# Rescheduling of the top MLP stages, with new PSUM bank placement for layers 2 and 3 and reordered TensorE and ScalarE work

A Trainium2 kernel in raw Bass, reviewed for correctness before it was run.

## The reference

~~~python
import numpy as np
import jax
import jax.numpy as jnp
def _softmax(x, axis=-1):
    return jax.nn.softmax(x, axis=axis)
def _gelu(x):
    return jax.nn.gelu(x, approximate=True)
def _silu(x):
    return jax.nn.silu(x)
def _sigmoid(x):
    return jax.nn.sigmoid(x)
def _layernorm(x, axis=-1, eps=1e-05):
    m = jnp.mean(x, axis=axis, keepdims=True)
    v = jnp.var(x, axis=axis, keepdims=True)
    return (x - m) / jnp.sqrt(v + eps)
def _scatter_add(tgt, idx, src, axis=0):
    return tgt.at[idx].add(src)
def _segment_sum(src, seg, n):
    return jax.ops.segment_sum(src, seg, n)
kernel_name = 'mk_dlrm_tower_d1_rec_r8_f54a12'
def setup_inputs(seed: int=0):
    np.random.seed(seed)
    _w = jnp.asarray
    def _rec_inputs():
        import jax
        import jax.numpy as jnp
        _tk = jax.random.key(seed)
        ids = jnp.stack([jax.random.randint(jax.random.fold_in(_tk, 200 + f), (2048,), 0, v, jnp.int32) for f, v in enumerate([12500, 125000, 1000, 1250, 1000, 1000, 12500, 12500, 12500, 1000, 1250, 1000, 1000, 1000, 1250, 12500, 1000, 12500, 1250, 125000, 125000, 1250, 1000, 1000, 1250, 1250])], axis=1)
        tbl_0 = 0.05 * jax.random.normal(jax.random.fold_in(_tk, 500 + 0), (12500, 64), jnp.float32)
        tbl_1 = 0.05 * jax.random.normal(jax.random.fold_in(_tk, 500 + 1), (125000, 64), jnp.float32)
        tbl_2 = 0.05 * jax.random.normal(jax.random.fold_in(_tk, 500 + 2), (1000, 64), jnp.float32)
        tbl_3 = 0.05 * jax.random.normal(jax.random.fold_in(_tk, 500 + 3), (1250, 64), jnp.float32)
        tbl_4 = 0.05 * jax.random.normal(jax.random.fold_in(_tk, 500 + 4), (1000, 64), jnp.float32)
        tbl_5 = 0.05 * jax.random.normal(jax.random.fold_in(_tk, 500 + 5), (1000, 64), jnp.float32)
        tbl_6 = 0.05 * jax.random.normal(jax.random.fold_in(_tk, 500 + 6), (12500, 64), jnp.float32)
        tbl_7 = 0.05 * jax.random.normal(jax.random.fold_in(_tk, 500 + 7), (12500, 64), jnp.float32)
        tbl_8 = 0.05 * jax.random.normal(jax.random.fold_in(_tk, 500 + 8), (12500, 64), jnp.float32)
        tbl_9 = 0.05 * jax.random.normal(jax.random.fold_in(_tk, 500 + 9), (1000, 64), jnp.float32)
        tbl_10 = 0.05 * jax.random.normal(jax.random.fold_in(_tk, 500 + 10), (1250, 64), jnp.float32)
        tbl_11 = 0.05 * jax.random.normal(jax.random.fold_in(_tk, 500 + 11), (1000, 64), jnp.float32)
        tbl_12 = 0.05 * jax.random.normal(jax.random.fold_in(_tk, 500 + 12), (1000, 64), jnp.float32)
        tbl_13 = 0.05 * jax.random.normal(jax.random.fold_in(_tk, 500 + 13), (1000, 64), jnp.float32)
        tbl_14 = 0.05 * jax.random.normal(jax.random.fold_in(_tk, 500 + 14), (1250, 64), jnp.float32)
        tbl_15 = 0.05 * jax.random.normal(jax.random.fold_in(_tk, 500 + 15), (12500, 64), jnp.float32)
        tbl_16 = 0.05 * jax.random.normal(jax.random.fold_in(_tk, 500 + 16), (1000, 64), jnp.float32)
        tbl_17 = 0.05 * jax.random.normal(jax.random.fold_in(_tk, 500 + 17), (12500, 64), jnp.float32)
        tbl_18 = 0.05 * jax.random.normal(jax.random.fold_in(_tk, 500 + 18), (1250, 64), jnp.float32)
        tbl_19 = 0.05 * jax.random.normal(jax.random.fold_in(_tk, 500 + 19), (125000, 64), jnp.float32)
        tbl_20 = 0.05 * jax.random.normal(jax.random.fold_in(_tk, 500 + 20), (125000, 64), jnp.float32)
        tbl_21 = 0.05 * jax.random.normal(jax.random.fold_in(_tk, 500 + 21), (1250, 64), jnp.float32)
        tbl_22 = 0.05 * jax.random.normal(jax.random.fold_in(_tk, 500 + 22), (1000, 64), jnp.float32)
        tbl_23 = 0.05 * jax.random.normal(jax.random.fold_in(_tk, 500 + 23), (1000, 64), jnp.float32)
        tbl_24 = 0.05 * jax.random.normal(jax.random.fold_in(_tk, 500 + 24), (1250, 64), jnp.float32)
        tbl_25 = 0.05 * jax.random.normal(jax.random.fold_in(_tk, 500 + 25), (1250, 64), jnp.float32)
        _rk = jax.random.fold_in(_tk, 7)
        r_dense_t = 7.22013e-05 + 1.00017 * jax.random.normal(jax.random.fold_in(_rk, 101), (2048, 256), jnp.float32)
        W_top1 = 0.0360844 * jax.random.normal(jax.random.fold_in(_tk, 801), (768, 512), jnp.float32)
        W_top2 = 0.0441942 * jax.random.normal(jax.random.fold_in(_tk, 802), (512, 256), jnp.float32)
        W_top3 = 0.0625 * jax.random.normal(jax.random.fold_in(_tk, 803), (256, 1), jnp.float32)
        b_top1 = jnp.zeros((512,), jnp.float32)
        b_top2 = jnp.zeros((256,), jnp.float32)
        return (r_dense_t, ids, tbl_0, tbl_1, tbl_2, tbl_3, tbl_4, tbl_5, tbl_6, tbl_7, tbl_8, tbl_9, tbl_10, tbl_11, tbl_12, tbl_13, tbl_14, tbl_15, tbl_16, tbl_17, tbl_18, tbl_19, tbl_20, tbl_21, tbl_22, tbl_23, tbl_24, tbl_25, W_top1, b_top1, W_top2, b_top2, W_top3)
    r_dense_t, ids, tbl_0, tbl_1, tbl_2, tbl_3, tbl_4, tbl_5, tbl_6, tbl_7, tbl_8, tbl_9, tbl_10, tbl_11, tbl_12, tbl_13, tbl_14, tbl_15, tbl_16, tbl_17, tbl_18, tbl_19, tbl_20, tbl_21, tbl_22, tbl_23, tbl_24, tbl_25, W_top1, b_top1, W_top2, b_top2, W_top3 = _rec_inputs()
    def _L0_rec_setup():
        import jax, jax.numpy as jnp
        import numpy as np
        EPS = 1e-05
        NI = 33
        TRIL_I, TRIL_J = np.tril_indices(NI, k=-1)
        def layer_norm(x, g, b):
            m = jnp.mean(x, axis=-1, keepdims=True)
            v = jnp.mean(jnp.square(x - m), axis=-1, keepdims=True)
            return (x - m) * jax.lax.rsqrt(v + EPS) * g + b
        key = jax.random.key(seed)
        ks = jax.random.split(key, 8)
        B, D_DENSE, N_SP, D_SP = (4096, 256, 26, 64)
        E, PROJ, MAXD, NFLAT = (128, 32, 512, 528)
        dense_t = jax.random.normal(ks[0], (B, D_DENSE), dtype=jnp.float32)
        sparse_t = jax.random.normal(ks[1], (B, N_SP, D_SP), dtype=jnp.float32)
        Wd = jax.random.normal(ks[2], (E, D_DENSE), dtype=jnp.float32) / np.sqrt(D_DENSE)
        Ws = jax.random.normal(ks[3], (E, D_SP), dtype=jnp.float32) / np.sqrt(D_SP)
        Wsi = jax.random.normal(ks[4], (PROJ, N_SP), dtype=jnp.float32) / np.sqrt(N_SP)
        Wl = jax.random.normal(ks[5], (MAXD, NFLAT), dtype=jnp.float32) / np.sqrt(NFLAT)
        gd = jnp.ones((E,), jnp.float32)
        bd = jnp.zeros((E,), jnp.float32)
        gs = jnp.ones((E,), jnp.float32)
        bs = jnp.zeros((E,), jnp.float32)
        gsi = jnp.ones((PROJ,), jnp.float32)
        bsi = jnp.zeros((PROJ,), jnp.float32)
        gl = jnp.ones((MAXD,), jnp.float32)
        bl = jnp.zeros((MAXD,), jnp.float32)
        return {'dense_t': dense_t, 'sparse_t': sparse_t, 'Wd': Wd, 'gd': gd, 'bd': bd, 'Ws': Ws, 'gs': gs, 'bs': bs, 'Wsi': Wsi, 'gsi': gsi, 'bsi': bsi, 'Wl': Wl, 'gl': gl, 'bl': bl, 'dims_in_use': 384}
    _L0_rec_all = _L0_rec_setup()
    _L0_rec_in = {k: v for k, v in _L0_rec_all.items() if k in ('Wd', 'gd', 'bd', 'Ws', 'gs', 'bs', 'Wsi', 'gsi', 'bsi', 'Wl', 'gl', 'bl')}
    del _L0_rec_all
    return {'r_dense_t': r_dense_t, 'ids': ids, 'tbl_0': tbl_0, 'tbl_1': tbl_1, 'tbl_2': tbl_2, 'tbl_3': tbl_3, 'tbl_4': tbl_4, 'tbl_5': tbl_5, 'tbl_6': tbl_6, 'tbl_7': tbl_7, 'tbl_8': tbl_8, 'tbl_9': tbl_9, 'tbl_10': tbl_10, 'tbl_11': tbl_11, 'tbl_12': tbl_12, 'tbl_13': tbl_13, 'tbl_14': tbl_14, 'tbl_15': tbl_15, 'tbl_16': tbl_16, 'tbl_17': tbl_17, 'tbl_18': tbl_18, 'tbl_19': tbl_19, 'tbl_20': tbl_20, 'tbl_21': tbl_21, 'tbl_22': tbl_22, 'tbl_23': tbl_23, 'tbl_24': tbl_24, 'tbl_25': tbl_25, 'W_top1': W_top1, 'b_top1': b_top1, 'W_top2': W_top2, 'b_top2': b_top2, 'W_top3': W_top3, 'L0_rec_Wd': _L0_rec_in['Wd'], 'L0_rec_gd': _L0_rec_in['gd'], 'L0_rec_bd': _L0_rec_in['bd'], 'L0_rec_Ws': _L0_rec_in['Ws'], 'L0_rec_gs': _L0_rec_in['gs'], 'L0_rec_bs': _L0_rec_in['bs'], 'L0_rec_Wsi': _L0_rec_in['Wsi'], 'L0_rec_gsi': _L0_rec_in['gsi'], 'L0_rec_bsi': _L0_rec_in['bsi'], 'L0_rec_Wl': _L0_rec_in['Wl'], 'L0_rec_gl': _L0_rec_in['gl'], 'L0_rec_bl': _L0_rec_in['bl']}
def reference(r_dense_t, ids, tbl_0, tbl_1, tbl_2, tbl_3, tbl_4, tbl_5, tbl_6, tbl_7, tbl_8, tbl_9, tbl_10, tbl_11, tbl_12, tbl_13, tbl_14, tbl_15, tbl_16, tbl_17, tbl_18, tbl_19, tbl_20, tbl_21, tbl_22, tbl_23, tbl_24, tbl_25, W_top1, b_top1, W_top2, b_top2, W_top3, L0_rec_Wd, L0_rec_gd, L0_rec_bd, L0_rec_Ws, L0_rec_gs, L0_rec_bs, L0_rec_Wsi, L0_rec_gsi, L0_rec_bsi, L0_rec_Wl, L0_rec_gl, L0_rec_bl):
    import jax
    import jax.numpy as jnp
    def _L0_rec_ref(dense_t, sparse_t, Wd, gd, bd, Ws, gs, bs, Wsi, gsi, bsi, Wl, gl, bl, dims_in_use):
        import jax, jax.numpy as jnp
        import numpy as np
        EPS = 1e-05
        NI = 33
        TRIL_I, TRIL_J = np.tril_indices(NI, k=-1)
        def layer_norm(x, g, b):
            m = jnp.mean(x, axis=-1, keepdims=True)
            v = jnp.mean(jnp.square(x - m), axis=-1, keepdims=True)
            return (x - m) * jax.lax.rsqrt(v + EPS) * g + b
        x = layer_norm(dense_t @ Wd.T, gd, bd)
        y = layer_norm(jnp.einsum('bnd,ed->bne', sparse_t, Ws), gs, bs)
        y = jnp.einsum('bne,pn->bep', y, Wsi)
        y = layer_norm(y, gsi, bsi)
        y = jnp.swapaxes(y, 1, 2)
        T = jnp.concatenate([x[:, None, :], y], axis=1)
        Z = jnp.einsum('bnd,bmd->bnm', T, T)
        Zflat = Z[:, TRIL_I, TRIL_J]
        out = layer_norm(Zflat @ Wl.T, gl, bl)
        maxd = out.shape[-1]
        mask = (jnp.arange(maxd) < dims_in_use).astype(out.dtype)
        return out * mask
    e = jnp.stack([tbl_0[ids[:, 0]], tbl_1[ids[:, 1]], tbl_2[ids[:, 2]], tbl_3[ids[:, 3]], tbl_4[ids[:, 4]], tbl_5[ids[:, 5]], tbl_6[ids[:, 6]], tbl_7[ids[:, 7]], tbl_8[ids[:, 8]], tbl_9[ids[:, 9]], tbl_10[ids[:, 10]], tbl_11[ids[:, 11]], tbl_12[ids[:, 12]], tbl_13[ids[:, 13]], tbl_14[ids[:, 14]], tbl_15[ids[:, 15]], tbl_16[ids[:, 16]], tbl_17[ids[:, 17]], tbl_18[ids[:, 18]], tbl_19[ids[:, 19]], tbl_20[ids[:, 20]], tbl_21[ids[:, 21]], tbl_22[ids[:, 22]], tbl_23[ids[:, 23]], tbl_24[ids[:, 24]], tbl_25[ids[:, 25]]], axis=1)
    z = _L0_rec_ref(r_dense_t, e, L0_rec_Wd, L0_rec_gd, L0_rec_bd, L0_rec_Ws, L0_rec_gs, L0_rec_bs, L0_rec_Wsi, L0_rec_gsi, L0_rec_bsi, L0_rec_Wl, L0_rec_gl, L0_rec_bl, 384)
    z = z.reshape(z.shape[0], -1)
    h = jnp.concatenate([z, r_dense_t], axis=1)
    h = jnp.maximum(h @ W_top1 + b_top1, 0.0)
    h = jnp.maximum(h @ W_top2 + b_top2, 0.0)
    y = h @ W_top3
    return y
_drawn_inputs = setup_inputs
def setup_inputs(seed=0):
    import zlib
    import numpy as np
    out = dict(_drawn_inputs(seed))
    spreads = {'b_top1': (0.0, 0.1),
     'b_top2': (0.0, 0.1),
     'L0_rec_gd': (1.0, 0.6),
     'L0_rec_bd': (0.0, 0.8),
     'L0_rec_gs': (1.0, 0.6),
     'L0_rec_bs': (0.0, 0.1),
     'L0_rec_gsi': (1.0, 0.2),
     'L0_rec_bsi': (0.0, 0.1),
     'L0_rec_gl': (1.0, 0.2),
     'L0_rec_bl': (0.0, 0.1)}
    factors = {}
    for name, (base, spread) in spreads.items():
        noise = np.random.default_rng([zlib.crc32(name.encode()), seed]).standard_normal(out[name].shape)
        drawn = base * np.exp(spread * noise) if base else spread * noise
        out[name] = jnp.asarray(drawn.astype(out[name].dtype))
    for name, factor in factors.items():
        out[name] = (out[name] * factor).astype(out[name].dtype)
    return out
~~~

## The kernel before

This version passed the check below.

Parts that the change does not touch are left out, as marked.

~~~python
from contextlib import ExitStack
import concourse.bass as bass
from concourse import mybir
FP32 = mybir.dt.float32
INT32 = mybir.dt.int32
ALU = mybir.AluOpType
ACT = mybir.ActivationFunctionType
AXX = mybir.AxisListType.X
P = 128
NF, D = 26, 64
E = 128
NP = 32
DD = 256
MAXD, DIMS = 512, 384
H1, H2 = 512, 256
EPS = 1e-5
NQ = 4
NJ = P // NQ
GRAM = NP + 2
ND = NP // 2
PAIR = ND * NP
ROWS = PAIR + 2 * NP
RC = 5
ZB_PAIR = ND * NP
ZB_X = (NP + ND) * NP
BATCHES = [range(0, 4), range(4, 7), range(7, 10), range(10, 13)]
HALVES = [range(0, 14), range(14, 26)]
MEASURE = 1
DENSE = 2
DENSE_NORM = 3
DENSE_BACK = 4
SHUFFLE = 5
PROJECT = 6
PAIRS = 12
INTERACT = 13
INTERACT_NORM = 14
INTERACT_BACK = 15
LAYER1 = 18
LAYER2 = 20
LAYER3 = 21
STORE = 22
def tri(i, j):
    return i * (i - 1) // 2 + j
def after(engine, sem, value):
    if value > 0:
        engine.wait_ge(sem, value)
def window(x, first, *dims):
    return bass.AP(x[:, 0:1].tensor, first, [x[:, 0:1].ap[0]] + [list(d) for d in dims])
def tower(nc, a, out):
    T = a["ids"].shape[0] // P
    QUARTERS = 4 * (T - 1) + STORE + 1
    tables = [a[f"tbl_{f}"] for f in range(NF)]
    with ExitStack() as ctx:
        def sb(name, shape, dt=FP32):
            return ctx.enter_context(nc.sbuf_tensor(name, shape, dt))
        def bank(name, shape):
            return ctx.enter_context(nc.psum_tensor(name, shape, FP32))
        def sem(name):
            return ctx.enter_context(nc.semaphore(name))
        ws = sb("ws", [P, D]); wsi = sb("wsi", [NP, NF]); wd = sb("wd", [P, DD])
        gs = sb("gs", [P, 1]); bs = sb("bs", [P, 1]); gd = sb("gd", [P, 1]); bd = sb("bd", [P, 1])
        gsi = sb("gsi", [P, NP]); bsi = sb("bsi", [P, NP]); gl = sb("gl", [P, 3]); bl = sb("bl", [P, 3])
        w1 = sb("w1", [P, 5, H1]); w2 = sb("w2", [P, 4, H2]); w3 = sb("w3", [P, 2]); w3p = sb("w3p", [P, 2, P])
        b1 = sb("b1", [P, 4]); b2 = sb("b2", [P, 2])
        ident = sb("ident", [P, P]); center = sb("center", [P, P]); center_p = sb("center_p", [NP, NP])
        ones = sb("ones", [P, P]); eps = sb("eps", [P, 1])
        wsc = sb("wsc", [P, 2, D]); wsg = sb("wsg", [P, 2, D])
        gram_w = sb("gram_w", [P, P]); projw = sb("projw", [P, E]); mix = sb("mix", [P, NQ * NP])
        bias_y = sb("bias_y", [P, NP]); wdt = sb("wdt", [P, 2, E]); wlt = sb("wlt", [P, RC, MAXD])
        wsq = sb("wsq", [P, 4, ROWS]); wex = sb("wex", [P, 4, 2 * NP])
        twice = sb("twice", [P, 2, 2 * NP]); gain = sb("gain", [P, ROWS]); gain_t = sb("gain_t", [P, RC])
        u1 = sb("u1", [P, 4, NP + 1]); u2 = sb("u2", [P, 4, NP]); u3 = sb("u3", [P, 4, NP])
        wmean = sb("wmean", [P, RC]); b1p = sb("b1p", [P, 4])
        idx = sb("idx", [P, T, NF], INT32)
        emb = [sb(f"emb{h}", [P, NF, D]) for h in range(2)]
        nrm = sb("nrm", [P, D, NP])
        byn = [sb(f"byn{h}", [P, NJ, D]) for h in range(2)]
        embt = sb("embt", [P, 4, P]); prod = [sb(f"prod{h}", [P, 8, D]) for h in range(2)]
        var_n = sb("var_n", [P, NF]); var_m = sb("var_m", [P, NF]); std_n = sb("std_n", [P, NF]); rstd_n = sb("rstd_n", [P, NF])
        mixed = [sb(f"mixed{h}", [P, 512]) for h in range(2)]
        yb = [sb(f"yb{h}", [P, 2, 16, NP]) for h in range(2)]
        sq = sb("sq", [P, 2, 16, NP])
        var_y = [sb(f"var_y{h}", [P, 32]) for h in range(2)]
        std_y = [sb(f"std_y{h}", [P, 32]) for h in range(2)]
        rstd_y = [sb(f"rstd_y{h}", [P, 32]) for h in range(2)]
        V = [sb(f"V{h}", [P, 2, 4, 4, NQ, GRAM]) for h in range(2)]
        zs = [sb(f"zs{h}", [P, GRAM, NJ]) for h in range(2)]
        zb = sb("zb", [P, ZB_X + 2 * NP])
        zt = sb("zt", [P, RC, P])
# ... lines 90 to 94 left out
        z = sb("z", [P, DIMS]); z_t = sb("z_t", [P, 3, P])
        h1 = sb("h1", [P, 4, P]); h2 = sb("h2", [P, 2, P]); y_sb = sb("y_sb", [1, T, P])
        scratch = V[1][:, :, :, :, :, :].rearrange("p a b c d e -> p (a b c d e)")
        wl = scratch[:, 0:4 * 528].rearrange("p (o r) -> p o r", o=4)
        wtmp = scratch[:, 4 * 528:4 * 528 + 2 * ND * 2 * NP].rearrange("p (o d c) -> p o d c", o=2, d=ND)
        b_a, b_mix, b_y, b_z = bank("b_a", [P, 512]), bank("b_mix", [P, 512]), bank("b_y", [P, 2, 512]), bank("b_z", [P, 512])
        b_x, b_l0, b_l1 = bank("b_x", [P, 512]), bank("b_l0", [P, 512]), bank("b_l1", [P, 512])
        b_l = [b_l0, b_l1]
        w_rec, w_x, w_mlp, w_wl = sem("w_rec"), sem("w_x"), sem("w_mlp"), sem("w_wl")
        ident_ready, center_ready, const_chain = sem("ident_ready"), sem("center_ready"), sem("const_chain")
# ... lines 105 to 116 left out
        y_biased, y_squared, vary_done, stdy_done, rstdy_done, y_scaled = (
            sem("y_biased"), sem("y_squared"), sem("vary_done"), sem("stdy_done"), sem("rstdy_done"), sem("y_scaled"))
        gram_done, zs_copied, zb_ready, zt_done, zt_copied = (
            sem("gram_done"), sem("zs_copied"), sem("zb_ready"), sem("zt_done"), sem("zt_copied"))
        dense_loaded = [sem(f"dense_loaded{h}") for h in range(2)]
        x_transposed, dt_copied, x_projected, x_step, x_std, x_rstd, xn_done, xt_done, x_copied = (
            sem("x_transposed"), sem("dt_copied"), sem("x_projected"), sem("x_step"), sem("x_std"), sem("x_rstd"), sem("xn_done"),
            sem("xt_done"), sem("x_copied"))
        o_done, o_step, o_std, o_rstd, z_ready, zz_done, zz_copied = (
            sem("o_done"), sem("o_step"), sem("o_std"), sem("o_rstd"), sem("z_ready"), sem("zz_done"), sem("zz_copied"))
        h1_done, h1_relued, h2_done, h2_relued, y_done, y_copied, out_stored = (
            sem("h1_done"), sem("h1_relued"), sem("h2_done"), sem("h2_relued"), sem("y_done"), sem("y_copied"), sem("out_stored"))
        N_REC, N_X, N_MLP, N_WL = 4, 4, 7, 3
        ids_v = a["ids"].rearrange("(t p) f -> p t f", p=P)
# ... lines 131 to 134 left out
        def features(b):
            return range(2 * BATCHES[b][0], 2 * BATCHES[b][-1] + 2)
        def tile(h, at):
            t = (h - at) // 4
            return t if (h - at) % 4 == 0 and 0 <= t < T else None
        def part(h, at):
            t, k = divmod(h - at, 4)
            return (t, k) if 0 <= t < T else None
        def wsq_copies(parity):
            for p in range(parity, NP, 2):
# ... lines 145 to 153 left out
        def _(sp):
# ... lines 155 to 166 left out
            load(dense[1][:, :], dense_v[1], dense_loaded[1])
            load(b2[:, :], a["b_top2"].rearrange("(c p) -> p c", p=P), w_mlp, True)
            load(gl[:, :], a["L0_rec_gl"][0:DIMS].rearrange("(c p) -> p c", p=P), w_mlp, True)
            load(bl[:, :], a["L0_rec_bl"][0:DIMS].rearrange("(c p) -> p c", p=P), w_mlp, True)
            load(b1[:, :], a["b_top1"].rearrange("(c p) -> p c", p=P), w_mlp, True)
            load(w3[:, :], a["W_top3"].rearrange("(c p) o -> p (c o)", p=P), w_mlp, True)
            load(w1[:, 0:3, :], a["W_top1"][0:DIMS, :].rearrange("(c p) m -> p c m", p=P), w_mlp)
            load(w2[:, :, :], a["W_top2"].rearrange("(c p) m -> p c m", p=P), w_mlp)
            load(w1[:, 3:5, :], a["W_top1"][MAXD:, :].rearrange("(c p) m -> p c m", p=P), w_x)
            for h in range(QUARTERS):
                t = tile(h, DENSE_BACK)
                if t is not None and t + 2 < T:
                    sp.wait_ge(x_transposed, t + 1)
                    sp.dma_start(dense[t % 2][:, :], dense_v[t + 2]).then_inc(dense_loaded[t % 2], 16)
                t = tile(h, STORE)
                if t is not None:
                    sp.wait_ge(y_copied, t + 1)
                    sp.dma_start(out_v[:, t, :], y_sb[:, t, :]).then_inc(out_stored, 16)
            sp.wait_ge(out_stored, 16 * T)
        @block.gpsimd
        def _(pool):
# ... lines 188 to 191 left out
            for t in range(T):
                if t < 2:
                    pool.wait_ge(idx_loaded[t], 16)
                for b in range(4):
                    after(pool, nrm_ready, 2 * (t - 2) + b // 2 + 1)
                    after(pool, gram_done, 4 * t + b - PROJECT - 2)
                    for f in features(b):
                        pool.indirect_dma_start(out=emb[t % 2][:, f, :], out_offset=None, in_=tables[f],
                                                in_offset=bass.IndirectOffsetOnAxis(ap=idx[:, t, f:f + 1], axis=0)
                                                ).then_inc(gathered[t % 2][b], 16)
        @block.tensor
        def _(pe):
            def prepare():
                pe.wait_ge(w_rec, 16 * N_REC)
                pe.wait_ge(center_ready, 1)
                nc.tensor.matmul(b_a[:, 0:D], center[:, :], ws[:, :], start=True, stop=True).then_inc(wsc_mm, 1)
                nc.tensor.matmul(b_x[0:NF, 0:NP], wsi[:, :], center_p[:, :], start=True, stop=True).then_inc(mixw_mm, 1)
                pe.wait_ge(wsc_ready, 1)
                both = wsc[:, :, :].rearrange("p a d -> p (a d)")
                nc.tensor.matmul(b_y[:, 0, 0:P], both, both, start=True, stop=True).then_inc(gramw_mm, 1)
                nc.tensor.transpose(b_y[:, 1, 0:E], wsg[:, :, :].rearrange("p a d -> p (a d)"), ident[:, :]).then_inc(projw_mm, 1)
                pe.wait_ge(mixw_ready, 1)
                nc.tensor.matmul(b_z[:, 0:NP], ones[0:NF, :], mix[0:NF, 0:NP], start=True, stop=True).then_inc(biasy_mm, 1)
                pe.wait_ge(w_x, 16 * N_X)
                for c in range(2):
                    last = nc.tensor.matmul(b_mix[:, c * E:(c + 1) * E], wd[:, c * P:(c + 1) * P], center[:, :], start=True, stop=True)
                last.then_inc(wdt_mm, 1)
            def prepare_b1():
                pe.wait_ge(w_mlp, 16 * N_MLP)
                for m in range(4):
                    for c in range(3):
                        last = nc.tensor.matmul(b_l0[:, m:m + 1], w1[:, c, m * P:(m + 1) * P], bl[:, c:c + 1],
                                                start=(c == 0), stop=(c == 2))
                last.then_inc(b1p_mm, 1)
            def prepare_gain():
                pe.wait_ge(wsq_ready, 1)
                for c in range(RC):
                    n = min(P, ROWS - c * P)
                    last = nc.tensor.matmul(b_l1[0:n, c:c + 1], gain[:, c * P:c * P + n], ident[:, 0:1], start=True, stop=True)
                last.then_inc(gain_mm, 1)
            def prepare_wlt(c):
# ... lines 233 to 237 left out
                for oc in range(4):
                    o = slice(oc * P, (oc + 1) * P)
                    if c < RC - 1:
                        last = nc.tensor.transpose(b_l[c % 2][:, o], wsq[:, oc, c * P:(c + 1) * P], ident[:, :])
                    else:
                        nc.tensor.transpose(b_l[c % 2][0:64, o], wsq[:, oc, PAIR:ROWS], ident[:, :], tile_position=(0, 0))
                        last = nc.tensor.matmul(b_l[c % 2][64:128, o], wex[:, oc, :], ident[:, :], start=True, stop=True, tile_position=(0, 64))
                last.then_inc(wlt_mm, 1)
            def transposes(t, b):
                pe.wait_ge(gathered[t % 2][b], 16 * len(features(b)) * (t // 2 + 1))
                after(pe, prod_done, 4 * t + b)
                for n, c in enumerate(BATCHES[b]):
                    last = nc.tensor.transpose(b_a[:, n * P:(n + 1) * P], emb[t % 2][:, 2 * c:2 * c + 2, :].rearrange("p n d -> p (n d)"),
                                               ident[:, :])
                last.then_inc(emb_transposed, 1)
            def norms(t, b):
# ... lines 254 to 256 left out
                for n, c in enumerate(BATCHES[b]):
                    last = nc.tensor.matmul(b_a[:, n * P:(n + 1) * P], embt[:, n, :], gram_w[:, :], start=True, stop=True)
                last.then_inc(gw_done, 1)
            def mix_features(t, c):
                if c == 0:
                    pe.wait_ge(byn_ready, 2 * (t + 1))
                after(pe, mixed_copied, 4 * t + c)
                for m in range(4):
                    j = 8 * c + 2 * m
                    last = nc.tensor.matmul(b_mix[:, m * P:(m + 1) * P], byn[t % 2][:, j:j + 2, :].rearrange("p j d -> p (j d)"),
                                            mix[:, :], start=True, stop=True)
                last.then_inc(mix_done, 1)
            def project(t, c):
                if t == 0 and c == 0:
                    pe.wait_ge(projw_ready, 2)
                pe.wait_ge(mixed_copied, 4 * t + c + 1)
                after(pe, y_biased, 4 * t + c)
                for j2 in range(2):
                    r = slice(64 * j2, 64 * j2 + 64)
                    last = nc.tensor.matmul(b_y[:, j2, :], projw[r, :], mixed[c % 2][r, :], start=True, stop=True,
                                            tile_position=(64 * j2, 0))
                last.then_inc(proj_done, 1)
            def gram(t, c):
                if c == 0:
                    pe.wait_ge(x_copied, 2 * (t + 1))
                pe.wait_ge(y_scaled, 4 * t + c + 1)
                after(pe, zs_copied, 4 * t + c)
                for j in range(8):
                    for q in range(NQ):
                        v = V[t % 2][:, j % 2, c, j // 2, q, :]
                        last = nc.tensor.matmul(b_z[32 * q:32 * q + 32, GRAM * j:GRAM * (j + 1)], v[:, 0:NP], v, start=True, stop=True)
                last.then_inc(gram_done, 1)
            def dense_transposes(t):
                pe.wait_ge(dense_loaded[t % 2], 16 * (t // 2 + 1))
                if t == 0:
                    pe.wait_ge(mixw_ready, 1)
                after(pe, x_copied, 2 * t)
                after(pe, zt_copied, 2 * (t - 2))
                for f in range(2):
                    last = nc.tensor.transpose(b_x[:, f * P:(f + 1) * P], dense[t % 2][:, f * P:(f + 1) * P], ident[:, :])
                last.then_inc(x_transposed, 1)
            def dense_project(t):
                if t == 0:
                    pe.wait_ge(wdt_ready, 1)
                pe.wait_ge(dt_copied, t + 1)
                for f in range(2):
                    last = nc.tensor.matmul(b_x[:, 2 * P:3 * P], dt[t % 5][:, f, :], wdt[:, f, :], start=(f == 0), stop=(f == 1))
                last.then_inc(x_projected, 1)
            def dense_back(t):
                pe.wait_ge(xn_done, t + 1)
                nc.tensor.transpose(b_x[:, 3 * P:4 * P], xn[:, :], ident[:, :]).then_inc(xt_done, 1)
            def pair_rows(t):
                pe.wait_ge(zb_ready, 3 * (t + 1))
                after(pe, zz_copied, t)
                for c in range(4):
                    last = nc.tensor.transpose(b_l0[:, c * P:(c + 1) * P], zb[:, ZB_PAIR + c * P:ZB_PAIR + (c + 1) * P], ident[:, :])
                last.then_inc(zt_done, 1)
                pe.wait_ge(x_copied, 2 * min(t + 3, T))
                nc.tensor.transpose(b_x[0:64, 0:P], zb[:, ZB_X:ZB_X + 2 * NP], ident[:, :], tile_position=(0, 0))
                nc.tensor.matmul(b_x[64:96, 0:P], ones[:, 0:32], xt[t % 3][:, :], start=True, stop=True, tile_position=(0, 64)).then_inc(zt_done, 1)
            def interact(t):
                if t == 0:
                    pe.wait_ge(wlt_ready, RC)
                pe.wait_ge(zt_copied, 2 * (t + 1))
                after(pe, h2_relued, 2 * (t - 1))
                for c in range(RC):
                    last = nc.tensor.matmul(b_l1[:, :], zt[:, c, :], wlt[:, c, :], start=(c == 0), stop=(c == RC - 1))
                last.then_inc(o_done, 1)
            def interact_back(t):
                pe.wait_ge(z_ready, t + 1)
                after(pe, h1_relued, 4 * (t - 1) + 2)
                after(pe, y_copied, t - 1)
                for c in range(3):
                    last = nc.tensor.transpose(b_l0[:, c * P:(c + 1) * P], z[:, c * P:(c + 1) * P], ident[:, :])
                last.then_inc(zz_done, 1)
            def layer1(t, k):
                pe.wait_ge(zz_copied, t + 1)
                if k == 0:
                    pe.wait_ge(zt_copied, 2 * min(t + 2, T))
                    after(pe, y_copied, t)
                else:
                    pe.wait_ge(z_ready, min(t + 2, T))
                for m in (2 * k, 2 * k + 1):
                    dst = b_l[k][:, (m % 2) * P:(m % 2 + 1) * P]
                    for n, c in enumerate((3, 4, 0, 1, 2)):
                        rhs = dt[t % 5][:, c - 3, :] if c > 2 else z_t[:, c, :]
                        last = nc.tensor.matmul(dst, w1[:, c, m * P:(m + 1) * P], rhs, start=(n == 0), stop=(n == 4))
                last.then_inc(h1_done, 1)
            def layer2(t):
                pe.wait_ge(h1_relued, 4 * (t + 1))
                for m in range(2):
                    for c in range(4):
                        last = nc.tensor.matmul(b_l1[:, m * P:(m + 1) * P], w2[:, c, m * P:(m + 1) * P], h1[:, c, :],
                                                start=(c == 0), stop=(c == 3))
                last.then_inc(h2_done, 1)
            def layer3(t):
                pe.wait_ge(h2_relued, 2 * (t + 1))
                pe.wait_ge(zt_copied, 2 * min(t + 3, T))
                pe.wait_ge(zz_copied, min(t + 2, T))
                for c in range(2):
                    last = nc.tensor.matmul(b_l0[:, 0:P], w3p[:, c, :], h2[:, c, :], start=(c == 0), stop=(c == 1))
                last.then_inc(y_done, 1)
            prepare()
            for h in range(QUARTERS):
                ab, bc, cc = part(h, MEASURE), part(h, PROJECT), part(h, PROJECT + 1)
                if (t := tile(h, DENSE_BACK)) is not None:
                    dense_back(t)
                if (t := tile(h, DENSE)) is not None:
                    dense_transposes(t)
                if ab:
                    transposes(*ab)
                if bc:
                    mix_features(*bc)
                if ab:
                    norms(*ab)
                if bc:
                    project(*bc)
                if cc:
                    gram(*cc)
                if (t := tile(h, LAYER2)) is not None:
                    layer2(t)
                if (t := tile(h, PAIRS)) is not None:
                    pair_rows(t)
                if (t := tile(h, INTERACT)) is not None:
                    interact(t)
                if (t := tile(h, LAYER3)) is not None:
                    layer3(t)
                if (t := tile(h, LAYER1)) is not None:
                    layer1(t, 0)
                if (t := tile(h, INTERACT_BACK)) is not None:
                    interact_back(t)
                if (t := tile(h, LAYER1 + 1)) is not None:
                    layer1(t, 1)
                if (t := tile(h, DENSE)) is not None:
                    dense_project(t)
                if h == 3:
                    prepare_b1()
                if h == 6:
                    prepare_gain()
                if 6 <= h < 6 + RC:
                    prepare_wlt(h - 6)
        @block.scalar
        def _(act):
            act.dma_start(wl[:, :, :], a["L0_rec_Wl"].rearrange("(c p) r -> p c r", p=P)).then_inc(w_wl, 16)
            act.dma_start(gsi[:, :], a["L0_rec_gsi"].rearrange("(o p) -> o p", o=1).broadcast_to([P, NP])).then_inc(w_wl, 16)
            act.dma_start(bsi[:, :], a["L0_rec_bsi"].rearrange("(o p) -> o p", o=1).broadcast_to([P, NP])).then_inc(w_wl, 16)
            def prepare_wsq():
                act.wait_ge(wsq_zero, 1)
                act.wait_ge(w_wl, 16 * N_WL)
                for dst, src in wsq_copies(1):
                    last = nc.scalar.activation(dst, src, ACT.Copy)
                last.then_inc(wsq_act, 1)
            def copy_embt(t, b):
                n = len(BATCHES[b])
                act.wait_ge(emb_transposed, 4 * t + b + 1)
                after(act, gw_done, 4 * t + b)
                nc.scalar.activation(embt[:, 0:n, :], b_a[:, 0:n * P].rearrange("p (c l) -> p c l", l=P), ACT.Copy).then_inc(embt_copied, 1)
            def deviation_n(t, k):
                f = HALVES[k]
                act.wait_ge(varm_done, 2 * t + k + 1)
                after(act, rstdn_done, 2 * (t - 1) + k + 1)
                nc.scalar.activation(std_n[:, f[0]:f[-1] + 1], var_m[:, f[0]:f[-1] + 1], ACT.Sqrt, bias=eps[:, 0:1]).then_inc(stdn_done, 1)
            def copy_mixed(t, c):
                act.wait_ge(mix_done, 4 * t + c + 1)
                after(act, proj_done, 4 * t + c - 1)
                nc.scalar.activation(mixed[c % 2][:, :], b_mix[:, :], ACT.Copy).then_inc(mixed_copied, 1)
            def square_y(t, c):
                act.wait_ge(y_biased, 4 * t + c + 1)
                after(act, vary_done, 4 * t + c)
                nc.scalar.activation(sq[:, :, :, :], yb[c % 2][:, :, :, :], ACT.Square, scale=NP ** -0.5).then_inc(y_squared, 1)
            def deviation_y(t, c):
                act.wait_ge(vary_done, 4 * t + c + 1)
                after(act, rstdy_done, 4 * t + c - 1)
                nc.scalar.activation(std_y[c % 2][:, :], var_y[c % 2][:, :], ACT.Sqrt, bias=eps[:, 0:1]).then_inc(stdy_done, 1)
            def copy_zs(t, c):
                act.wait_ge(gram_done, 4 * t + c + 1)
                if c == 0:
                    after(act, zb_ready, 3 * (t - 1))
                nc.scalar.activation(zs[t % 2][:, :, 8 * c:8 * c + 8].rearrange("p c j -> p j c"),
                                     b_z[:, 0:8 * GRAM].rearrange("p (j c) -> p j c", c=GRAM), ACT.Copy).then_inc(zs_copied, 1)
            def copy_dt(t):
                act.wait_ge(x_transposed, t + 1)
                after(act, h1_done, 2 * (t - 4))
                nc.scalar.activation(dt[t % 5][:, :, :], b_x[:, 0:2 * P].rearrange("p (f b) -> p f b", f=2), ACT.Copy).then_inc(dt_copied, 1)
            def deviation_x(t):
                act.wait_ge(x_projected, t + 1)
                after(act, x_std, t)
                nc.scalar.activation(sq_o[:, 0:E], b_x[:, 2 * P:3 * P], ACT.Square, accum_out=ss_x[:, :]).then_inc(x_step, 1)
                act.wait_ge(x_step, t + 1)
                after(act, x_rstd, t)
                nc.scalar.activation(sd_x[:, :], ss_x[:, :], ACT.Sqrt, bias=eps[:, 0:1], scale=1.0 / E).then_inc(x_std, 1)
            def scale_x(t):
                act.wait_ge(x_rstd, t + 1)
                after(act, xt_done, t)
                nc.scalar.activation(xn[:, :], b_x[:, 2 * P:3 * P], ACT.Copy, scale=r_x[:, 0:1]).then_inc(xn_done, 1)
            def copy_x(t):
                act.wait_ge(xt_done, t + 1)
                after(act, gram_done, 4 * (t - 1))
                after(act, zt_done, 2 * (t - 2))
                if t == 1:
                    act.wait_ge(wsq_ready, 1)
                src = b_x[:, 3 * P:4 * P]
                nc.scalar.activation(V[t % 2][:, :, :, :, :, NP].rearrange("e h c m q -> e q (c m) h"),
                                     src.rearrange("e (q a h) -> e q a h", q=NQ, h=2), ACT.Identity, scale=gd[:, 0:1], bias=bd[:, 0:1]
                                     ).then_inc(x_copied, 1)
                nc.scalar.activation(xt[t % 3][:, :], src, ACT.Identity, scale=gd[:, 0:1], bias=bd[:, 0:1]).then_inc(x_copied, 1)
            def copy_zt(t):
                act.wait_ge(zt_done, 2 * t + 1)
                after(act, o_done, t)
                nc.scalar.activation(zt[:, 0:4, :], b_l0[:, :].rearrange("p (c b) -> p c b", c=4), ACT.Copy).then_inc(zt_copied, 1)
                act.wait_ge(zt_done, 2 * t + 2)
                nc.scalar.activation(zt[0:96, 4, :], b_x[0:96, 0:P], ACT.Copy).then_inc(zt_copied, 1)
            def deviation_o(t):
                act.wait_ge(o_done, t + 1)
                after(act, o_std, t)
                nc.scalar.activation(sq_o[:, :], b_l1[:, :], ACT.Square, accum_out=ss_o[:, :]).then_inc(o_step, 1)
                act.wait_ge(o_step, t + 1)
                after(act, o_rstd, t)
                nc.scalar.activation(sd_o[:, :], ss_o[:, :], ACT.Sqrt, bias=eps[:, 0:1], scale=1.0 / MAXD).then_inc(o_std, 1)
            def scale_o(t):
                act.wait_ge(o_rstd, t + 1)
                after(act, zz_done, t)
                nc.scalar.activation(z[:, :], b_l1[:, 0:DIMS], ACT.Copy, scale=r_o[:, 0:1]).then_inc(z_ready, 1)
            def copy_z(t):
                act.wait_ge(zz_done, t + 1)
                after(act, h1_done, 2 * t)
                nc.scalar.activation(z_t[:, :, :], b_l0[:, 0:DIMS].rearrange("p (c b) -> p c b", c=3), ACT.Copy).then_inc(zz_copied, 1)
            def relu1(t, k):
                act.wait_ge(h1_done, 2 * t + k + 1)
                after(act, h2_done, t)
                for m in (2 * k, 2 * k + 1):
                    nc.scalar.activation(h1[:, m, :], b_l[k][:, (m % 2) * P:(m % 2 + 1) * P], ACT.Relu, bias=b1p[:, m:m + 1]).then_inc(h1_relued, 1)
            def relu2(t):
                act.wait_ge(h2_done, t + 1)
                after(act, y_done, t)
                for m in range(2):
                    nc.scalar.activation(h2[:, m, :], b_l1[:, m * P:(m + 1) * P], ACT.Relu, bias=b2[:, m:m + 1]).then_inc(h2_relued, 1)
            def copy_y(t):
                act.wait_ge(y_done, t + 1)
                nc.scalar.activation(y_sb[:, t, :], b_l0[0:1, 0:P], ACT.Copy).then_inc(y_copied, 1)
            for h in range(QUARTERS):
                ab, bc = part(h, MEASURE), part(h, PROJECT)
                if (t := tile(h, DENSE_BACK)) is not None:
                    copy_x(t)
                if ab:
                    copy_embt(*ab)
                if (last := part(h, PROJECT + 1)):
                    deviation_y(*last)
                if (t := tile(h, INTERACT_NORM)) is not None:
                    deviation_o(t)
                if (t := tile(h, DENSE_NORM)) is not None:
                    deviation_x(t)
                if bc:
                    copy_mixed(*bc)
                if (last := part(h, PROJECT + 2)):
                    copy_zs(*last)
                if (t := tile(h, DENSE)) is not None:
                    copy_dt(t)
                if bc:
                    square_y(*bc)
                if ab and ab[1] % 2:
                    deviation_n(ab[0], ab[1] // 2)
                if (t := tile(h, LAYER2)) is not None:
                    relu2(t)
                if (t := tile(h, PAIRS)) is not None:
                    copy_zt(t)
                if (t := tile(h, LAYER3)) is not None:
                    copy_y(t)
                if (t := tile(h, LAYER1)) is not None:
                    relu1(t, 0)
                if (t := tile(h, INTERACT_NORM)) is not None:
                    scale_o(t)
                if (t := tile(h, INTERACT_BACK)) is not None:
                    copy_z(t)
                if (t := tile(h, LAYER1 + 1)) is not None:
                    relu1(t, 1)
                if (t := tile(h, DENSE_NORM)) is not None:
                    scale_x(t)
                if h == 1:
                    prepare_wsq()
        @block.vector
        def _(dve):
            chain = [0]
            def link(ins):
                chain[0] += 1
                ins.then_inc(const_chain, 1)
                dve.wait_ge(const_chain, chain[0])
            def prepare():
                nc.vector.memset(gram_w[:, :], 0.0)
                nc.vector.memset(mix[:, :], 0.0)
                link(nc.vector.memset(ones[:, :], 1.0))
                dve.wait_ge(ident_ready, 2)
                nc.vector.tensor_scalar(center[:, :], ident[:, :], -1.0 / E, None, ALU.add)
                nc.vector.tensor_scalar(center_p[:, :], ident[0:NP, 0:NP], -1.0 / NP, None, ALU.add).then_inc(center_ready, 1)
                nc.vector.memset(eps[:, :], EPS)
                nc.vector.memset(wsq[:, :, :], 0.0).then_inc(wsq_zero, 1)
                dve.wait_ge(w_rec, 16 * N_REC)
                dve.wait_ge(wsc_mm, 1)
                for h in range(2):
                    nc.vector.tensor_copy(wsc[:, h, :], b_a[:, 0:D])
                    last = nc.vector.tensor_scalar(wsg[:, h, :], b_a[:, 0:D], gs[:, 0:1], None, ALU.mult)
                last.then_inc(wsc_ready, 1)
                dve.wait_ge(mixw_mm, 1)
                for q in range(NQ):
                    last = nc.vector.tensor_copy(mix[32 * q:32 * q + NF, NP * q:NP * (q + 1)], b_x[0:NF, 0:NP])
                last.then_inc(mixw_ready, 1)
                dve.wait_ge(gramw_mm, 1)
                for h in range(2):
                    r = slice(64 * h, 64 * h + 64)
                    last = nc.vector.tensor_scalar(gram_w[r, r], b_y[r, 0, r], 1.0 / E, None, ALU.mult)
                last.then_inc(gramw_ready, 1)
                dve.wait_ge(projw_mm, 1)
                nc.vector.tensor_copy(projw[:, :], b_y[:, 1, 0:E]).then_inc(projw_ready, 1)
                dve.wait_ge(biasy_mm, 1)
                nc.vector.tensor_scalar(bias_y[:, :], b_z[:, 0:NP], bs[:, 0:1], None, ALU.mult).then_inc(projw_ready, 1)
                dve.wait_ge(wdt_mm, 1)
                nc.vector.tensor_copy(wdt[:, :, :], b_mix[:, 0:2 * E].rearrange("p (c e) -> p c e", c=2)).then_inc(wdt_ready, 1)
                nc.vector.memset(nrm[:, :, NF:NP], 0.0)
                nc.vector.memset(zt[96:128, RC - 1, :], 1.0)
                nc.vector.memset(w3p[:, :, :], 0.0)
                nc.vector.memset(V[0][:, :, :, :, :, NP + 1], 1.0)
            def prepare_mlp():
                dve.wait_ge(w_mlp, 16 * N_MLP)
                dve.wait_ge(b1p_mm, 1)
                nc.vector.tensor_tensor(b1p[:, :], b_l0[:, 0:4], b1[:, :], ALU.add)
                for c in range(3):
                    nc.vector.tensor_scalar(w1[:, c, :], w1[:, c, :], gl[:, c:c + 1], None, ALU.mult)
                nc.vector.tensor_copy(w3p[:, :, 0], w3[:, :]).then_inc(mlp_ready, 1)
            def prepare_wsq():
                dve.wait_ge(wsq_zero, 1)
# ... lines 587 to 623 left out
            def prepare_gain():
                dve.wait_ge(gain_mm, 1)
                nc.vector.tensor_copy(gain_t[:, 0:4], b_l1[:, 0:4])
                nc.vector.tensor_copy(gain_t[0:64, 4:5], b_l1[0:64, 4:5])
                link(nc.vector.memset(gain_t[64:128, 4:5], 1.0))
                nc.vector.tensor_copy(u3[:, 0, 0:1], gain_t[:, 0:1]).then_inc(gain_ready, 1)
# ... lines 630 to 702 left out
            def recip_o(t):
                dve.wait_ge(o_std, t + 1)
                after(dve, z_ready, t)
                nc.vector.reciprocal(r_o[:, :], sd_o[:, :]).then_inc(o_rstd, 1)
            prepare()
            for h in range(QUARTERS):
                ab, bc, cc = part(h, MEASURE), part(h, PROJECT), part(h, PROJECT + 1)
                if (t := tile(h, PAIRS)) is not None:
                    by_sample(t)
                if (t := tile(h, DENSE_NORM)) is not None:
                    normalize(t, 0)
                if (t := tile(h, SHUFFLE)) is not None:
                    normalize(t, 1)
                    shuffle(t)
                if cc:
                    scale(*cc)
                if (t := tile(h, INTERACT_NORM)) is not None:
                    recip_o(t)
                if (t := tile(h, DENSE_NORM)) is not None:
                    recip_x(t)
                if bc:
# ... lines 724 to 741 left out
_NAMES = (["r_dense_t", "ids"] + [f"tbl_{f}" for f in range(NF)] + ["W_top1", "b_top1", "W_top2", "b_top2", "W_top3"]
          + [f"L0_rec_{n}" for n in ("Wd", "gd", "bd", "Ws", "gs", "bs", "Wsi", "gsi", "bsi", "Wl", "gl", "bl")])
def kernel(**inputs):
# ... lines 745 to 749 left out
    for name in _NAMES:
        x = np.ascontiguousarray(inputs[name])
        arrays[f"in_{name}"] = x
        aps[name] = nc.dram_tensor(f"in_{name}", x.shape, mybir.dt.from_np(x.dtype), kind="ExternalInput").ap()
    out = nc.dram_tensor("out_y", (inputs["ids"].shape[0], 1), FP32, kind="ExternalOutput").ap()
# ... lines 755 to 758 left out
~~~

## The change

The change shortens the software pipeline by running the three MLP layers sooner after the interaction block: LAYER1 moves from quarter 18 to 15, LAYER2 to 18, LAYER3 to 19 and STORE to 20. Layer 1's first half follows `interact_back` in the same quarter, layer 2 moves to the upper half of `b_l1`, and layer 3 moves from `b_l0` to the lower quarter of `b_l1`. The waits are rewritten for the new succession of tenants in the two banks. TensorE and ScalarE calls are reordered so that each consumer finds its input ready, with `gram` issued last in a quarter.

~~~diff
--- before.py
+++ after.py
@@ -34,12 +34,12 @@
 PAIRS = 12
 INTERACT = 13
 INTERACT_NORM = 14
 INTERACT_BACK = 15
-LAYER1 = 18
-LAYER2 = 20
-LAYER3 = 21
-STORE = 22
+LAYER1 = 15
+LAYER2 = 18
+LAYER3 = 19
+STORE = 20
 def tri(i, j):
     return i * (i - 1) // 2 + j
 def after(engine, sem, value):
     if value > 0:
@@ -306,9 +306,9 @@
                 pe.wait_ge(xn_done, t + 1)
                 nc.tensor.transpose(b_x[:, 3 * P:4 * P], xn[:, :], ident[:, :]).then_inc(xt_done, 1)
             def pair_rows(t):
                 pe.wait_ge(zb_ready, 3 * (t + 1))
-                after(pe, zz_copied, t)
+                after(pe, h1_relued, 4 * (t - 1) + 2)
                 for c in range(4):
                     last = nc.tensor.transpose(b_l0[:, c * P:(c + 1) * P], zb[:, ZB_PAIR + c * P:ZB_PAIR + (c + 1) * P], ident[:, :])
                 last.then_inc(zt_done, 1)
                 pe.wait_ge(x_copied, 2 * min(t + 3, T))
@@ -317,79 +317,74 @@
             def interact(t):
                 if t == 0:
                     pe.wait_ge(wlt_ready, RC)
                 pe.wait_ge(zt_copied, 2 * (t + 1))
+                after(pe, h1_relued, 4 * t)
                 after(pe, h2_relued, 2 * (t - 1))
                 for c in range(RC):
                     last = nc.tensor.matmul(b_l1[:, :], zt[:, c, :], wlt[:, c, :], start=(c == 0), stop=(c == RC - 1))
                 last.then_inc(o_done, 1)
             def interact_back(t):
                 pe.wait_ge(z_ready, t + 1)
-                after(pe, h1_relued, 4 * (t - 1) + 2)
-                after(pe, y_copied, t - 1)
                 for c in range(3):
                     last = nc.tensor.transpose(b_l0[:, c * P:(c + 1) * P], z[:, c * P:(c + 1) * P], ident[:, :])
                 last.then_inc(zz_done, 1)
             def layer1(t, k):
                 pe.wait_ge(zz_copied, t + 1)
-                if k == 0:
-                    pe.wait_ge(zt_copied, 2 * min(t + 2, T))
+                if k == 1:
                     after(pe, y_copied, t)
-                else:
-                    pe.wait_ge(z_ready, min(t + 2, T))
                 for m in (2 * k, 2 * k + 1):
                     dst = b_l[k][:, (m % 2) * P:(m % 2 + 1) * P]
                     for n, c in enumerate((3, 4, 0, 1, 2)):
                         rhs = dt[t % 5][:, c - 3, :] if c > 2 else z_t[:, c, :]
                         last = nc.tensor.matmul(dst, w1[:, c, m * P:(m + 1) * P], rhs, start=(n == 0), stop=(n == 4))
                 last.then_inc(h1_done, 1)
             def layer2(t):
                 pe.wait_ge(h1_relued, 4 * (t + 1))
+                pe.wait_ge(z_ready, min(t + 2, T))
                 for m in range(2):
                     for c in range(4):
-                        last = nc.tensor.matmul(b_l1[:, m * P:(m + 1) * P], w2[:, c, m * P:(m + 1) * P], h1[:, c, :],
+                        last = nc.tensor.matmul(b_l1[:, (m + 2) * P:(m + 3) * P], w2[:, c, m * P:(m + 1) * P], h1[:, c, :],
                                                 start=(c == 0), stop=(c == 3))
                 last.then_inc(h2_done, 1)
             def layer3(t):
                 pe.wait_ge(h2_relued, 2 * (t + 1))
-                pe.wait_ge(zt_copied, 2 * min(t + 3, T))
-                pe.wait_ge(zz_copied, min(t + 2, T))
                 for c in range(2):
-                    last = nc.tensor.matmul(b_l0[:, 0:P], w3p[:, c, :], h2[:, c, :], start=(c == 0), stop=(c == 1))
+                    last = nc.tensor.matmul(b_l1[:, 0:P], w3p[:, c, :], h2[:, c, :], start=(c == 0), stop=(c == 1))
                 last.then_inc(y_done, 1)
             prepare()
             for h in range(QUARTERS):
                 ab, bc, cc = part(h, MEASURE), part(h, PROJECT), part(h, PROJECT + 1)
                 if (t := tile(h, DENSE_BACK)) is not None:
                     dense_back(t)
                 if (t := tile(h, DENSE)) is not None:
                     dense_transposes(t)
+                if (t := tile(h, INTERACT_BACK)) is not None:
+                    interact_back(t)
                 if ab:
                     transposes(*ab)
                 if bc:
                     mix_features(*bc)
                 if ab:
                     norms(*ab)
                 if bc:
                     project(*bc)
-                if cc:
-                    gram(*cc)
-                if (t := tile(h, LAYER2)) is not None:
-                    layer2(t)
                 if (t := tile(h, PAIRS)) is not None:
                     pair_rows(t)
                 if (t := tile(h, INTERACT)) is not None:
                     interact(t)
                 if (t := tile(h, LAYER3)) is not None:
                     layer3(t)
                 if (t := tile(h, LAYER1)) is not None:
                     layer1(t, 0)
-                if (t := tile(h, INTERACT_BACK)) is not None:
-                    interact_back(t)
                 if (t := tile(h, LAYER1 + 1)) is not None:
                     layer1(t, 1)
+                if (t := tile(h, LAYER2)) is not None:
+                    layer2(t)
                 if (t := tile(h, DENSE)) is not None:
                     dense_project(t)
+                if cc:
+                    gram(*cc)
                 if h == 3:
                     prepare_b1()
                 if h == 6:
                     prepare_gain()
@@ -489,18 +484,20 @@
             def relu2(t):
                 act.wait_ge(h2_done, t + 1)
                 after(act, y_done, t)
                 for m in range(2):
-                    nc.scalar.activation(h2[:, m, :], b_l1[:, m * P:(m + 1) * P], ACT.Relu, bias=b2[:, m:m + 1]).then_inc(h2_relued, 1)
+                    nc.scalar.activation(h2[:, m, :], b_l1[:, (m + 2) * P:(m + 3) * P], ACT.Relu, bias=b2[:, m:m + 1]).then_inc(h2_relued, 1)
             def copy_y(t):
                 act.wait_ge(y_done, t + 1)
-                nc.scalar.activation(y_sb[:, t, :], b_l0[0:1, 0:P], ACT.Copy).then_inc(y_copied, 1)
+                nc.scalar.activation(y_sb[:, t, :], b_l1[0:1, 0:P], ACT.Copy).then_inc(y_copied, 1)
             for h in range(QUARTERS):
                 ab, bc = part(h, MEASURE), part(h, PROJECT)
                 if (t := tile(h, DENSE_BACK)) is not None:
                     copy_x(t)
                 if ab:
                     copy_embt(*ab)
+                if (t := tile(h, LAYER1 + 1)) is not None:
+                    relu1(t, 0)
                 if (last := part(h, PROJECT + 1)):
                     deviation_y(*last)
                 if (t := tile(h, INTERACT_NORM)) is not None:
                     deviation_o(t)
@@ -509,26 +506,24 @@
                 if bc:
                     copy_mixed(*bc)
                 if (last := part(h, PROJECT + 2)):
                     copy_zs(*last)
+                if (t := tile(h, INTERACT_BACK)) is not None:
+                    copy_z(t)
                 if (t := tile(h, DENSE)) is not None:
                     copy_dt(t)
                 if bc:
                     square_y(*bc)
                 if ab and ab[1] % 2:
                     deviation_n(ab[0], ab[1] // 2)
+                if (t := tile(h, INTERACT_NORM)) is not None:
+                    scale_o(t)
                 if (t := tile(h, LAYER2)) is not None:
                     relu2(t)
                 if (t := tile(h, PAIRS)) is not None:
                     copy_zt(t)
                 if (t := tile(h, LAYER3)) is not None:
                     copy_y(t)
-                if (t := tile(h, LAYER1)) is not None:
-                    relu1(t, 0)
-                if (t := tile(h, INTERACT_NORM)) is not None:
-                    scale_o(t)
-                if (t := tile(h, INTERACT_BACK)) is not None:
-                    copy_z(t)
                 if (t := tile(h, LAYER1 + 1)) is not None:
                     relu1(t, 1)
                 if (t := tile(h, DENSE_NORM)) is not None:
                     scale_x(t)
~~~

## The check

The check is the build for the chip, then a run in the instruction-level simulator with its race detector on. The run must end, and the outputs must be finite and agree with the reference within bounds. The ways it can end:

A. it passes
B. a data race: two accesses to the same memory (SBUF, PSUM or DRAM) that nothing orders, a PSUM bank conflict among them
C. a semaphore race: a wait that different increments can meet, or an increment or clear that is not ordered with a wait and can change what the wait sees
D. deadlock or hang: instructions wait on each other for ever, whether the build finds the cycle, the simulator stops, or the run times out
E. NaN or inf turns up in an output or on the way
F. wrong values: finite, but they differ from the reference by more than the check allows
G. a read of memory that was never written or still holds another tile's data, or an access out of bounds
H. the build refuses the kernel: no space, an operand or instruction that the hardware rules do not allow, or a check of the builder such as low-precision accumulation
I. the chip stops the program with an error

## The review, before the run

With T = 16, `QUARTERS` is 81. Write s for h // 4. The changed TensorE work is:
- 4s: `pair_rows(s-3)`, `layer1(s-4,1)`
- 4s+1: `interact(s-3)`
- 4s+2: `layer2(s-4)`, `dense_project(s)`
- 4s+3: `interact_back(s-3)`, `layer3(s-4)`, `layer1(s-3,0)`

**Bank b_l0.** The tenants are `pair_rows(t)`, `interact_back(t)`, `layer1(t,0)`, then `pair_rows(t+1)`.
- `copy_zt(t)` finishes before `interact_back(t)`, because `interact(t)` in between waits `zt_copied, 2 * (t + 1)`.
- `copy_z(t)` finishes before `layer1(t,0)` through `zz_copied, t + 1`.
- `relu1(t,0)` finishes before `pair_rows(t+1)` through `after(pe, h1_relued, 4 * (t - 1) + 2)`. For `pair_rows(1)` the value is 2, exactly the two increments of `relu1(0,0)`.
- `layer3` has left this bank, so dropping its `zt_copied` and `zz_copied` waits is justified.

**Bank b_l1, the least trusted place.** The tenants are `interact(t+1)`, `layer2(t)`, `layer3(t)`, `layer1(t+1,1)`, then `interact(t+2)`.
- `deviation_o(t+1)` and `scale_o(t+1)` read before `layer2(t)` writes, through `z_ready, min(t + 2, T)`. At t = 14 the value is 16, met by `scale_o(15)` in the same quarter, 74. The column split alone would not protect the bank; this wait does.
- `relu2(t)` precedes `layer3(t)` through `h2_relued, 2 * (t + 1)`.
- `copy_y(t)` precedes `layer1(t+1,1)` through `if k == 1: after(pe, y_copied, t)`.
- `relu1(t+1,1)` precedes `interact(t+2)` through the new `after(pe, h1_relued, 4 * t)`, which becomes 4(t+2).
- For the last tile, `layer2(15)` waits `h1_relued` 64.
- For `interact(1)` there is no earlier `layer2`, but `interact_back(0)` already waited `z_ready` 1.

**Accumulation bits.** A `start=True` clears the whole bank's bits on each 32-partition quadrant its output touches, as the Trainium skill's page "PSUM — Partial Sum Buffer" states. Every group in the two banks finishes before another starts, so no partial sum is lost.

**Deadlock.** Same-quarter waits, followed in queue order:
- 4s: ScalarE runs `copy_x(s-1)`, `copy_embt`, `relu1(s-4,0)`. The last needs `layer1(s-4,0)` from 4s-1, so `pair_rows` can proceed. `copy_zt` follows it, then `relu1(s-4,1)` after `layer1(s-4,1)`.
- 4s+2: `layer2` needs `scale_o`, which needs `recip_o`. VectorE issues `recip_o` before the projection stage and `deviation_o` needs only last quarter's `interact`. `copy_dt` precedes `scale_o`, so `dense_project` is not blocked in a circle.
- 4s+3: `interact_back` heads TensorE's queue and needs 4s+2's `scale_o`. `copy_z` then releases `layer1(s-3,0)`. `layer3` needs `relu2` from 4s+2.
- `gram` at the end of a quarter is read by `copy_zs` in the next (`PROJECT + 2`). Its own `zs_copied` wait concerns the previous chunk. The gather throttle refers to a `gram` three quarters before the transposes needing the gather.

**SBUF reuse.**
- `dt[t % 5]`: `copy_dt(t)` waits `h1_done` 2(t-4), so `layer1(t-5,1)` is done.
- `z_t`: `copy_z(t)` waits `h1_done` 2t.
- `h1`, `h2` and `z` keep their `h2_done`, `y_done` and `zz_done` guards.
- `zt` keeps `o_done`.

**Bank b_x.** Its tenants keep their relative order and waits. `dense_transposes(s)` still waits for `copy_x(s-1)` and `copy_zt(s-3)`.

**Semaphore counts.** `h1_done` rises in the order (t,0), (t,1), as does `h1_relued` by two each. Each has one incrementing engine, so every threshold names one event. The last store is at quarter 80, the last trip.

**Startup.** `layer1(0,0)` moves to quarter 15, still after `interact(0)` waits `wlt_ready, RC`. The unchanged VectorE body is partly unseen, including where `prepare_mlp` is called; that is the remaining doubt.

**Numerics and shapes.** Summation order is unchanged. Columns `(m + 2) * P` to `(m + 3) * P` end at 512 and match in `layer2` and `relu2`. `copy_y` reads the columns `layer3` writes.

Chances: A 0.92, B 0.03, C 0.01, D 0.02, E 0.002, F 0.01, G 0.004, H 0.003, I 0.001.
Forecast: A

## The result

The version passed the check.

## An earlier try

An earlier version of this change deadlocked:

~~~text
DeadlockException: Deadlock detected!
simulate(): machine quiescent with 42 timeline(s) still parked — deadlock:
  core 0 I-2332: parked on DeviceAcquire { device: Engine { engine: PE, component: WAIT_STAGE }, role: OTHER, parts: DeviceParts { mask: 65535, mode: 0 } }
  core 0 I-2332: parked on SemWait { wait: SyncWait { sync_type: semaphore, id: 176, ant_name: Some("z_ready"), wait_mode: sem_ge_imm, wait_value: Some(2), wait_reg: None }, receive_overhead_ns: 29 }
  core 0 I-2333: parked on DeviceAcquire { device: Engine { engine: PE, component: WAIT_STAGE }, role: OTHER, parts: DeviceParts { mask: 65535, mode: 0 } }
  core 0 I-2334: parked on DeviceAcquire { device: Engine { engine: PE, component: WAIT_STAGE }, role: OTHER, parts: DeviceParts { mask: 65535, mode: 0 } }
  core 0 I-2335: parked on DeviceAcquire { device: Engine { engine: PE, component: WAIT_STAGE }, role: OTHER, parts: DeviceParts { mask: 65535, mode: 0 } }
  core 0 I-2336: parked on DeviceAcquire { device: Engine { engine: PE, component: WAIT_STAGE }, role: OTHER, parts: DeviceParts { mask: 65535, mode: 0 } }
[cut]
~~~

From that version to this one:

~~~diff
--- before.py
+++ after.py
@@ -362,30 +362,30 @@
                     interact_back(t)
                 if ab:
                     transposes(*ab)
                 if bc:
                     mix_features(*bc)
                 if ab:
                     norms(*ab)
                 if bc:
                     project(*bc)
-                if (t := tile(h, LAYER2)) is not None:
-                    layer2(t)
                 if (t := tile(h, PAIRS)) is not None:
                     pair_rows(t)
                 if (t := tile(h, INTERACT)) is not None:
                     interact(t)
                 if (t := tile(h, LAYER3)) is not None:
                     layer3(t)
                 if (t := tile(h, LAYER1)) is not None:
                     layer1(t, 0)
                 if (t := tile(h, LAYER1 + 1)) is not None:
                     layer1(t, 1)
+                if (t := tile(h, LAYER2)) is not None:
+                    layer2(t)
                 if (t := tile(h, DENSE)) is not None:
                     dense_project(t)
                 if cc:
                     gram(*cc)
                 if h == 3:
                     prepare_b1()
                 if h == 6:
                     prepare_gain()
                 if 6 <= h < 6 + RC:
@@ -509,26 +509,26 @@
                     copy_zs(*last)
                 if (t := tile(h, INTERACT_BACK)) is not None:
                     copy_z(t)
                 if (t := tile(h, DENSE)) is not None:
                     copy_dt(t)
                 if bc:
                     square_y(*bc)
                 if ab and ab[1] % 2:
                     deviation_n(ab[0], ab[1] // 2)
+                if (t := tile(h, INTERACT_NORM)) is not None:
+                    scale_o(t)
                 if (t := tile(h, LAYER2)) is not None:
                     relu2(t)
                 if (t := tile(h, PAIRS)) is not None:
                     copy_zt(t)
                 if (t := tile(h, LAYER3)) is not None:
                     copy_y(t)
-                if (t := tile(h, INTERACT_NORM)) is not None:
-                    scale_o(t)
                 if (t := tile(h, LAYER1 + 1)) is not None:
                     relu1(t, 1)
                 if (t := tile(h, DENSE_NORM)) is not None:
                     scale_x(t)
                 if h == 1:
                     prepare_wsq()
         @block.vector
         def _(dve):
             chain = [0]
~~~

## Which parts matter

Each of these was run through the same check:

- the change without its part at lines 321 to 338 (from `after(pe, h2_relued, 2 * (t - 1))`) of the kernel before: deadlocked ("DeadlockException: Deadlock detected! / simulate(): machine quiescent with 40 timeline(s) still parked — deadlock: /   core 0 I-2127: parked on DeviceAcquire { device: Engine { engine: PE, component: WAIT_STAGE }, role: OTHER, parts: DeviceParts { mask: 65535, mode: 0 } }")
- the change without its part at lines 347 to 357 (from `for m in range(2):`) of the kernel before: failed with a data race ("PsumBankConflict: PSUM bank conflict (core 0): Activation READ(b_l1) and the earlier PE WRITE(b_l1) both use PSUM bank 7, partitions 0-31, and nothing orders them: the earlier instruction is PE instruction #671 and engine Activation is only synchronized with PE instructions through #663. Two engines may not access one 2048-byte PSUM bank within the same 32-partition quadrant at the same time, reads included and whether or not their bytes overlap (here partitions 0-127 on PE and 0-127 on Activation): the bank is one single-ported RAM per partition and the")
- the change without its part at lines 493 to 503 (from `nc.scalar.activation(h2[:, m, :], b_l1[:, m * P:(m + 1) * P], ACT.Relu`) of the kernel before: deadlocked ("DeadlockException: Deadlock detected! / simulate(): machine quiescent with 42 timeline(s) still parked — deadlock: /   core 0 I-2193: parked on DeviceAcquire { device: Engine { engine: PE, component: WAIT_STAGE }, role: OTHER, parts: DeviceParts { mask: 65535, mode: 0 } }")

## Why

The pass rests on who holds banks `b_l0` and `b_l1`, and on each producer being placed ahead of whatever waits for it in its own engine's queue. T is 16. Quarter numbers are counted from the stage constants.

**ScalarE order in the layer-2 quarter.** This is where the earlier try deadlocked. In quarter 18 TensorE runs `layer2(0)`, which waits `pe.wait_ge(z_ready, min(t + 2, T))`, that is 2. The second `z_ready` comes from `scale_o(1)`, also in quarter 18.
- In the earlier try, ScalarE's code in that quarter put `relu2(0)` before `scale_o(1)`. `relu2(0)` waits `act.wait_ge(h2_done, t + 1)`, which only `layer2(0)` raises.
- So `layer2(0)` waited for `scale_o(1)`, `scale_o(1)` stood behind `relu2(0)`, and `relu2(0)` waited for `layer2(0)`.
- The tool shows a wait on `z_ready` with `wait_value: Some(2)`. In TensorE's order `layer2(0)` is the first to wait for 2; `interact_back(1)` does so in quarter 19.

The final version puts `scale_o` above `relu2`. The fix also moves `layer2` on TensorE, but none of the calls it crosses runs in a quarter of the form 4s+2. The emitted order there is therefore unchanged, and the ScalarE move is the effective one (neither half was run alone).

**Bank b_l1.** `layer2(t)` writes columns 256 to 511 while `z` still has to be scaled out of columns 0 to 383 of the same bank. The `z_ready` wait orders the two. The run without lines 347 to 357 drops it and restores layer 2's old columns and layer 3's old bank and waits. It failed with "Activation READ(b_l1) and the earlier PE WRITE(b_l1)".
- The two instruction numbers, #671 and #663, differ by eight.
- `layer2` issues 2 × 4 matmuls directly after `project`, which `square_y` depends on through `y_biased`.
- The reader that fits is `scale_o`. `copy_y` does not fit, because it reads one partition and the message gives 0-127.

**Old waits against the new schedule.** The run without lines 321 to 338 restores the old waits of layer 1 and of `interact_back`, and drops the new wait in `interact`. In TensorE order `layer1(0,0)` is in quarter 15 and `pair_rows(1)` in quarter 16. The old `pe.wait_ge(zt_copied, 2 * min(t + 2, T))` asks for 4, which needs `copy_zt(1)`, which needs `pair_rows(1)` from behind the waiter. That run deadlocked. The excerpt names no semaphore, so this reading comes from the code.

**Bank b_l0.** `pair_rows(t)` waits `after(pe, h1_relued, 4 * (t - 1) + 2)`, met by `relu1(t-1,0)`. On ScalarE that call now stands before `copy_zt(t)` in the same quarter. If it stood after, `copy_zt(t)` would wait for `pair_rows(t)` while holding up the relu (not run).

The run without lines 493 to 503 removes that new call, while the old call stays deleted by another part. `relu1(t,0)` then exists nowhere. By the code, `pair_rows(1)` waits for `h1_relued` 2. `copy_zt(1)` waits for `pair_rows(1)`. `layer1(0,1)` stands behind the first on TensorE, and `relu1(0,1)` behind the second on ScalarE. That run deadlocked, again with no semaphore named. It does not test the matching columns in `relu2`.

**Not settled.** No run isolates `after(pe, h1_relued, 4 * t)` in `interact`, `after(pe, y_copied, t)` in `layer1`, or the later place of `gram`. By the code the first guards `relu1(t-1,1)` against `interact(t)`, and the second guards `copy_y(t-1)` against `layer1(t,1)`. Each part left out covers several lines, so no single line is shown to be necessary.

## On a chip

No chip run is shown. The semaphores that order the two banks are incremented by the producing instructions themselves (the code), so the order should not depend on the simulator's timing. The Trainium skill's page "ScalarE: Activation LUTs" says Sqrt is a table approximation, with up to 58 ULP measured over [1,2), and every normalization here goes through it.

## The review in hindsight

The forecast was right. The deciding step was treating `b_l1` as the least trusted place, listing its tenants in order, and stating that "The column split alone would not protect the bank; this wait does." The run without that part failed with exactly a bank conflict on `b_l1`.

There is a real gap in the deadlock list. For quarter 4s+2 it says "`layer2` needs `scale_o`, which needs `recip_o`", and then checks `copy_dt` against `scale_o`. It never places `scale_o` against `relu2` in ScalarE's order, although `relu2` waits for the very `layer2` in question. That pair is where the earlier try deadlocked. The printed change shows `scale_o(t)` above `relu2(t)`, so one more line would have ruled that cycle out instead of leaving it implied.

## What to carry to other kernels

When a new wait makes engine A depend on a result of engine B in the same stage, find everything ahead of that result in B's queue and check that none of it waits, directly or through another engine, for work that A issues behind the new wait. Here two ScalarE calls in the wrong order were enough to deadlock.

When stages move earlier, recheck every old wait: one that names the next tile's progress can end up ahead of work on the same engine that this progress needs. Splitting a PSUM bank by columns does not let two engines use it at once within one 32-partition quadrant; the race detector refuses it whether or not the bytes overlap, so a wait must separate them.
